# A change to a kernel

A Trainium2 kernel in raw Bass. Each change is traced through the code before it is run; then its result is given, and at the end why.

## The inputs

From the reference program:

~~~python
kernel_name = 'mk_pixart_resid_d1_seqx_r2_c351b1'
~~~

The reference program's inputs, by name, type and shape:

~~~text
x: float32 [8, 512, 512]
ctx_1024: float32 [8, 512, 512]
condB_pt: float32 [8]
_lenS2: int32 [8]
L0_xcond_W_a: float32 [512, 512]
L0_xcond_W_c: float32 [512, 1024]
L0_ffn_slot_init: float32 [64, 512]
L0_ffn_w1: float32 [1024, 256]
L0_ffn_b1: float32 [256]
L0_ffn_w2: float32 [256, 64]
L0_ffn_b2: float32 [64]
L0_ffn_tau: float32 [1]
L0_ffn_Wih: float32 [1536, 512]
L0_ffn_Whh: float32 [1536, 512]
L0_ffn_bih: float32 [1536]
L0_ffn_bhh: float32 [1536]
L0_ffn_wq: float32 [512, 128]
L0_ffn_bq: float32 [128]
L0_ffn_wk: float32 [512, 128]
L0_ffn_bk: float32 [128]
L0_ffn_wv: float32 [512, 512]
L0_ffn_bv: float32 [512]
L0_ffn_ln_g: float32 [512]
L0_ffn_ln_b: float32 [512]
L0_ffn_wvp: float32 [512, 512]
L0_ffn_bvp: float32 [512]
L0_ffn_wo: float32 [512, 512]
L0_ffn_bo: float32 [512]
~~~

## The kernel

This version passes the check below. Parts that the changes do not touch are left out, as marked.

~~~python
from contextlib import ExitStack
import concourse.bass as bass
from concourse import mybir
import numpy as np
F32, F32R, I32 = mybir.dt.float32, mybir.dt.float32r, mybir.dt.int32
ALU, ACT, AX = mybir.AluOpType, mybir.ActivationFunctionType, mybir.AxisListType
P = 128
NB, T, D = 8, 512, 512
KC = D // P
TPB = T // P
NT = NB * TPB
NPAIR = NB // 2
NS, TOPK = 64, 8
DQ, DH = D // 4, D // 2
HC = DH // P
GC = 3 * KC
REACH = 16.0
DEV = 128.0
WIN = 34
UNI, WS = WIN, WIN + 2
WG = 3
NG = -(-NB // WG)
WP = WG * WS
MASKED = 1.0e30
EPS = 1e-5
VECS = (("b1", HC), ("bih", GC), ("bhh", GC), ("bq", 1), ("bk", 1), ("ln_g", KC), ("ln_b", KC), ("bvp", KC))
SLOTS = NB * NS
HALF = D // 2
XW = HALF + 2
# ... lines 30 to 33 left out
TOPK_STEP = [TPB * b + 9 for b in range(NB - 1)] + [TPB * NB + 5]
SLOT_STEP = [TPB * b + 12 for b in range(NB)]
# ... lines 36 to 44 left out
def wait(eng, sem, value):
    if value > 0:
        eng.wait_ge(sem, value)
def live(t, lo=0, hi=NT):
    return lo <= t < hi
def program(nc, d):
# ... lines 51 to 56 left out
    def place(name, shape, dt, where):
        size = int(np.prod(shape[1:])) * 4
        at = cursor[where]
# ... lines 60 to 62 left out
    X = place("X", [P, NT, 2, XW], F32, "x")
# ... lines 64 to 71 left out
    GW_hi = place("GW_hi", [P, KC, WS + D], F32R, "a1")
    GW_lo = place("GW_lo", [P, KC, WS + D], F32R, "a1")
    EW3 = place("EW3", [WP, NB, D], F32R, "a1")
# ... lines 75 to 95 left out
    th = place("th", [P, D], F32, "a2")
# ... lines 97 to 101 left out
    hT_hi = place("hT_hi", [P, 2, KC, P], F32R, "a2")
    hT_lo = place("hT_lo", [P, 2, KC, P], F32R, "a2")
# ... lines 104 to 109 left out
    Wc2_raw = place("Wc2_raw", [P, KC, D], F32, "early")
    w1_raw = place("w1_raw", [P, KC, DH], F32, "early")
    w1b = place("w1b", [P, KC, DH], F32, "early")
# ... lines 113 to 122 left out
    at = place("at", [P, NPAIR, P], F32, "b2")
# ... lines 124 to 145 left out
    alT = place("alT", [P, NPAIR * TPB, P], F32, "keep")
    region("c4", cursor["keep"])
    SV = place("SV", [P, NPAIR, D], F32, "c4")
    siT = place("siT", [P, KC, SLOTS], F32, "keep")
# ... lines 150 to 153 left out
    ident = place("ident", [P, P], F32, "keep")
    ones = place("ones", [P, P], F32, "keep")
    first = place("first", [P, P], F32R, "keep")
    region("cm", cursor["keep"])
    cmean = place("cmean", [P, P], F32, "cm")
    A2 = place("A2", [P, 2, TPB, 2 * NS], F32, "keep")
    slotT = place("slotT", [P, KC, NS], F32, "keep")
    w2s = place("w2s", [P, HC, NS], F32, "keep")
    rows = place("rows", [P, D], F32, "keep")
    madd_r = place("madd_r", [P, NB * WS], F32R, "keep")
    bpr = rows[32:33, :]
    def small(name, cols, dt=F32, rows=P):
        return place(name, [rows, cols], dt, "keep")
    neghalf, half = small("neghalf", 4), small("halfmask", 2)
    st1, mr1 = small("st1", 6), place("mr1", [P, 4, 2], F32, "keep")
# ... lines 169 to 175 stand in the diff
    m8 = place("m8", [P, TPB, 8], F32, "keep")
    lgs, lsub, kept = (place(n, [P, TPB, NS], F32, "keep") for n in ("lgs", "lsub", "kept"))
    ksum, krec, kr = small("ksum", TPB), small("krec", TPB), small("kr", TPB)
    den, rden, sin = small("den", 1), small("rden", 1), small("sin", HALF)
    b2s = small("b2s", NS)
    hb, slotmean, itau, brz = small("hb", HC), small("slotmean", KC), small("itau", 1), small("brz", GC)
    wsum, wneg = small("wsum", KC), small("wneg", KC)
    nmax4, asum4, arec4 = (small(n, NPAIR) for n in ("nmax4", "asum4", "arec4"))
    stb, mrb, veb = (small(n, w) for n, w in (("stb", 6), ("mrb", 2), ("veb", 1)))
    vecs = small("vecs", sum(n for _, n in VECS))
    starts = np.cumsum([0] + [n for _, n in VECS]).tolist()
    b1, bih, bhh, bq, bk, lng, lnb, bvp = (vecs[:, a:a + n] for a, (_, n) in zip(starts, VECS))
# ... lines 188 to 207 left out
    EW_lo = place("EW_lo", [WP, NG, D], F32R, "ew")
    encf = place("encf", [P, TPB, P], F32, "ew")
    region("ew", cursor["ew"])
    ridx = place("ridx", [1, NB * WS], F32, "ew")
    assert cursor["ew"] <= persist_start + NPAIR * TPB * P * 4 + KC * SLOTS * 4
    region("c2", at_of("xhT"))
    OST = 8
    ost = place("ost", [P, OST, D], F32, "c2")
    region("c7", at_of("xT") + 2 * SLOTS * 4)
    stage = place("stage", [P, 2, TPB, P], F32, "c7")
# ... lines 218 to 231 stand in the diff
        return a.rearrange("p (h n) -> p h n", h=2)
    def dev_of(t):
        return X[:, t, 0, HALF + 1:HALF + 2]
    sems = {}
    def S(name):
        if name not in sems:
            sems[name] = ctx.enter_context(nc.semaphore("s_" + name))
        return sems[name]
    def bc(ap, n, axis):
        shape = list(ap.shape)
        return ap.unsqueeze(axis).broadcast_to(shape[:axis] + [n] + shape[axis:])
    def late(buf):
        return buf[:, 0, :].rearrange("p (c b s) -> p c b s", c=KC, s=NS)
    def mm3(pe, out, w_hi, w_lo, m_hi, m_lo, start, stop):
        pe.matmul(out, w_hi, m_hi, start=start, stop=False)
        pe.matmul(out, w_lo, m_hi, start=False, stop=False)
        return pe.matmul(out, w_hi, m_lo, start=False, stop=stop)
# ... lines 249 to 251 left out
    def chunks(name, lo=0, n=KC):
# ... lines 253 to 255 left out
    def _(sp):
        def x_load(t):
            sp.dma_start(tile_x(t), x_v[:, t, :, :]).then_inc(S(f"x_in{t % 4}"), 16)
        def xT_load(t):
            sp.dma_start(xT[:, t % 4, :, :], xT_v[:, :, t * P:(t + 1) * P]).then_inc(S(f"xT_in{t % 4}"), 16)
        for dst, src in ((win[:, :], d["win"]), (winrow[:, :], d["winrow"]), (leni[:, :], d["len"])):
            sp.dma_start(dst, src).then_inc(S("in_win"), 16)
# ... lines 263 to 266 left out
        sp.dma_start(Wc1T[:, :, :], chunks("WcT")).then_inc(S("in_wc1"), 16)
        sp.dma_start(Wc2_raw[:, :, :], chunks("WcT", KC)).then_inc(S("in_wc2"), 16)
# ... lines 269 to 271 left out
        sp.dma_start(w1_raw[:, :, :], chunks("w1")).then_inc(S("in_w1"), 16)
        sp.dma_start(w1b[:, :, :], chunks("w1", KC)).then_inc(S("in_w1"), 16)
        sp.dma_start(WvpT[:, :, :], chunks("WvpT")).then_inc(S("in_wo"), 16)
        sp.dma_start(Wo[:, :, :], chunks("wo")).then_inc(S("in_wo"), 16)
        sp.dma_start(WhhT[:, :, :], chunks("WhhT")).then_inc(S("in_whh"), 16)
        sp.wait_ge(S("flag"), 1)
        f = sp.value_load(flag[0:1, 0:1], min_val=0, max_val=NB)
        with sp.If(f > 0):
            with sp.Fori(0, NB * KC) as i:
                sp.wait_ge(S("u_read"), i + 1)
                b, c = i // KC, i % KC
                src = d["enc"].rearrange("(b l p) (c n) -> p b c l n", p=P, l=TPB, c=KC)
                sp.dma_start(encf[:, :, :], src[:, bass.ds(b, 1), bass.ds(c, 1), :, :]).then_inc(S("u_in"), 16)
        sp.wait_ge(S("ew"), 2 * NG)
        for bb in range(WG):
            for k, part in enumerate((EW_hi, EW_hi, EW_lo)):
                n = min(NG, -(-(NB - bb) // WG))
                sp.dma_start(EW3[k * WS:(k + 1) * WS, bb:bb + WG * (n - 1) + 1:WG, :].bitcast(F32),
                             part[bb * WS:(bb + 1) * WS, 0:n, :].bitcast(F32)).then_inc(S(f"ew3_{bb}"), 16)
        for t in range(4, NT):
            if t == 4:
                sp.wait_ge(S("g_mm"), KC)
            if t == 7:
                sp.wait_ge(S("ew_mm"), NG)
            if t == 11:
# ... lines 297 to 302 stand in the diff
        sp.wait_ge(S("cx"), NT)
        for c in range(KC):
            part = slice(3 * c * P, 3 * (c + 1) * P)
            sp.dma_start(WihT[:, :, part], chunks("WihT")[:, :, part]).then_inc(S(f"in_wih{c}"), 16)
        sp.dma_start(Wq[:, :, :], chunks("wq")).then_inc(S("in_qk"), 16)
        sp.dma_start(Wk[:, :, :], chunks("wk")).then_inc(S("in_qk"), 16)
        sp.dma_start(Wv[:, :, :], chunks("wv")).then_inc(S("in_v"), 16)
        sp.dma_start(bvr[:, :], d["bv"].broadcast_to([P, D])).then_inc(S("in_v"), 16)
        sp.dma_start(blockmask[:, :], d["blockmask"]).then_inc(S("in_v"), 16)
        for t in range(NT):
            sp.wait_ge(S("o"), t + 1)
            sp.dma_start(o_v[:, t, :], ost[:, t % OST, :]).then_inc(S(f"out{t % OST}"), 16)
        for i in range(OST):
            sp.wait_ge(S(f"out{i}"), 16 * (NT // OST))
    @block.gpsimd
    def _(pool):
        done = [0]
        def link(ins):
            done[0] += 1
            ins.then_inc(S("scale"), 1)
            pool.wait_ge(S("scale"), done[0])
        pool.memset(ident[:, :], 0.0).then_inc(S("zero"), 1)
        pool.memset(first[:, :].bitcast(F32), 0.0).then_inc(S("zero"), 1)
# ... lines 326 to 328 left out
        pool.memset(madd_r[:, :].bitcast(F32), 0.0).then_inc(S("const"), 1)
        pool.memset(cmean[:, :], -1.0 / D).then_inc(S("const"), 1)
# ... lines 331 to 339 left out
        for g in range(NG):
            pool.indirect_dma_start(encw[:, g, :], None, d["enc"],
                                    bass.IndirectOffsetOnAxis(ap=rowi[0:WP, g:g + 1], axis=0)).then_inc(S("encw"), 16)
        def keys(b):
            at = slice(b * WS, (b + 1) * WS)
            pool.tensor_copy(GW_hi[:, :, 0:WS], G_hi[:, :, at]).then_inc(S("keys"), 1)
            pool.tensor_copy(GW_lo[:, :, 0:WS], G_lo[:, :, at]).then_inc(S("keys"), 1)
        def scales1(t, n=2):
            pool.wait_ge(S("ag1"), t + n)
            c = slice(t % 4, t % 4 + n)
            wait(pool, S("sd1"), t // 2)
            link(pool.tensor_scalar(ve1[:, 0:n], mr1[:, c, 1], EPS, None, ALU.add))
            link(pool.tensor_tensor(rr1[:, c], ve1[:, 0:n], neghalf[:, 0:n], ALU.pow))
            pool.tensor_tensor(sd1[:, c], ve1[:, 0:n], rr1[:, c], ALU.mult).then_inc(S("sd1"), 1)
        def low_x(t):
            pool.wait_ge(S("hh"), t + 1)
            pool.tensor_tensor(hT_lo[:, t % 2, :, :], xT[:, t % 4, :, :], hT_hi[:, t % 2, :, :].bitcast(F32),
                               ALU.subtract).then_inc(S("hl"), 1)
        def residual(r):
            pool.wait_ge(S("th"), r + 1)
            pool.tensor_tensor(tile_x(r), tile_x(r), halves(th[:, :]), ALU.add).then_inc(S("x2"), 1)
        def scales2(r):
            pool.wait_ge(S("ag2"), r + 1)
            wait(pool, S("ms2"), r)
            link(pool.tensor_scalar(ve2[:, :], mr2[:, 1:2], EPS, None, ALU.add))
            pool.tensor_tensor(r2all[:, r:r + 1], ve2[:, :], neghalf[:, 0:1], ALU.pow).then_inc(S("rs2"), 1)
            pool.wait_ge(S("rs2"), r + 1)
            wait(pool, S("xn"), r)
            pool.tensor_scalar(nm2[:, :], mr2[:, 0:1], r2all[:, r:r + 1], -1.0, ALU.mult, ALU.mult).then_inc(S("nm2"), 1)
            link(pool.tensor_tensor(mr2[:, 1:2], ve2[:, :], r2all[:, r:r + 1], ALU.mult))
            pool.tensor_copy(X[:, r, :, HALF:XW], bc(mr2[:, :], 2, 1)).then_inc(S("ms2"), 1)
        def step(s):
# ... lines 372 to 379 stand in the diff
                scales1(s + 2)
            if s % TPB == TPB - 1 and live(s // TPB + 1, 0, NB):
# ... lines 382 to 387 stand in the diff
        for s in range(NT + 1):
            step(s)
        for c in range(KC):
            pool.wait_ge(S("gn"), c + 1)
            wait(pool, S("snt"), c - 1)
            pool.tensor_tensor(gd[:, c % 2, 0:EN].rearrange("p (b s) -> p b s", s=NS), bc(slotT[:, c, :], EB, 1),
                               gn[:, c % 2, 0:EN].rearrange("p (b s) -> p b s", s=NS), ALU.subtract).then_inc(S("gd"), 1)
        pool.wait_ge(S("gn"), 2 * KC)
        pool.wait_ge(S("snt"), KC)
        for b in range(NB - EB):
            pool.tensor_tensor(late(gd)[:, :, b, :], slotT[:, :, :], late(gn)[:, :, b, :], ALU.subtract).then_inc(S("gd"), 1)
# ... lines 399 to 402 left out
        for g in range(NPAIR):
            for par in range(2):
                pool.wait_ge(S("al_hi"), 2 * g + par + 1)
                pool.tensor_tensor(al_lo[:, par, :, :], stage[:, par, :, :], al_hi[:, par, :, :].bitcast(F32),
                                   ALU.subtract).then_inc(S("al_lo"), 1)
    @block.vector
    def _(v):
        count = {}
        def link(ins, name):
            count[name] = count.get(name, 0) + 1
            ins.then_inc(S(name), 1)
            v.wait_ge(S(name), count[name])
        def stats1(t):
            v.wait_ge(S(f"x_in{t % 4}"), 16 * (t // 4 + 1))
            wait(v, S("ag1"), t)
            link(v.bn_stats(st1[:, :], tile_x(t)), "stat")
            wait(v, S("sd1"), (t - 4) // 2 + 1)
            v.bn_aggr(mr1[:, t % 4, :], st1[:, :]).then_inc(S("ag1"), 1)
# ... lines 421 to 455 left out
        for c in range(KC):
            v.wait_ge(S("encT"), c + 1)
            v.tensor_copy(encWT[:, c, :], banks[c][:, 0:NG * WP]).then_inc(S("encWT"), 1)
        v.wait_ge(S("encWT"), KC)
        v.wait_ge(S("gall"), 1)
        with v.If(f > 0):
            v.sem_inc(S("u_out"), 1)
            with v.Fori(0, NB * KC) as i:
                v.wait_ge(S("u_mm"), i + 1)
                v.tensor_copy(encWT[:, bass.ds(i % KC, 1), bass.ds((i // KC) * WS + UNI, 1)],
                              bc(banks[7][:, 0:1], 1, 1)).then_inc(S("u_out"), 1)
# ... lines 467 to 474 left out
        link(v.tensor_scalar(b2s[:, :], b2s[:, :], itau[:, :], None, ALU.mult), "rt")
        link(v.tensor_reduce(slotmean[:, :], slotT[:, :, :], AX.X, ALU.add), "rt")
        v.tensor_scalar(slotmean[:, :], slotmean[:, :], 1.0 / NS, None, ALU.mult).then_inc(S("slotmean"), 1)
        link(v.tensor_tensor(brz[:, 0:2 * KC], bih[:, 0:2 * KC], bhh[:, 0:2 * KC], ALU.add), "rt")
        link(v.tensor_copy(brz[:, 2 * KC:], bhh[:, 2 * KC:]), "rt")
        stats1(1)
        stats1(2)
        for c in range(KC):
            v.wait_ge(S("g_mm"), c + 1)
            src = banks[4 + c][:, 0:NB * WS]
# ... lines 485 to 491 stand in the diff
        link(v.tensor_scalar(gw[0:WP, :], gw[0:WP, :], geo[:, 1:2], None, ALU.max), "rt")
        for g in range(NG):
            v.wait_ge(S("ew_mm"), g + 1)
            link(v.tensor_scalar(EW_hi[:, g, :], banks[4 + g][0:WP, :], gw[0:WP, g:g + 1], None, ALU.mult), "ew")
# ... lines 496 to 502 stand in the diff
        g3 = lambda a: a.rearrange("p (j s) -> p j s", s=NS)
        b3 = lambda a: a.rearrange("p (b s) -> p b s", s=NS)
        def early_slots(s):
            if s in RZ_AT:
                c = RZ_AT.index(s)
                w = c % 2
                wait(v, S("snt"), c - 1)
                for gate, (dst, name) in enumerate(((gr, "gr_in"), (gz, "gz_in"))):
                    v.wait_ge(S("gi"), 3 * c + gate + 1)
                    v.tensor_tensor(b3(dst[:, w, 0:EN]), b3(RING[gate][:, 0:EN]),
                                    bc(ghT[:, gate * KC + c, :], EB, 1), ALU.add).then_inc(S(name), 1)
            if s in N_AT:
# ... lines 515 to 520 left out
                v.tensor_tensor(gn[:, w, 0:EN], RING[2][:, 0:EN], gn[:, w, 0:EN], ALU.add).then_inc(S("gn_in"), 1)
            if s in NEW_AT:
# ... lines 523 to 527 left out
                v.scalar_tensor_tensor(SnT[:, c, 0:EN], gz[:, w, 0:EN], 0.5, gn[:, w, 0:EN], ALU.mult, ALU.add).then_inc(S("snt"), 1)
        def extras(s):
            if s == BIAS_STEP + 1:
                v.wait_ge(S("bp_mm"), 1)
                v.tensor_tensor(bpr, H1[32:33, :], bpr, ALU.add).then_inc(S("bp"), 1)
            if s == GATES_STEP + GATES_A:
                v.wait_ge(S("gh_mm"), GATES_A)
                v.tensor_tensor(ghT[:, 0:8, :], g3(SI[:, :]), bc(brz[:, 0:8], NS, 2), ALU.add).then_inc(S("gh"), 1)
            if s == GATES_STEP + GATES_A + 1:
                v.wait_ge(S("gh_mm"), GATES_A + 1)
                link(v.tensor_tensor(ghT[:, 8:12, :], g3(SI[:, 0:256]), bc(brz[:, 8:12], NS, 2), ALU.add), "rt")
                v.tensor_scalar(ghT[:, 8:12, :], ghT[:, 8:12, :], 0.5, None, ALU.mult).then_inc(S("gh"), 1)
        def low_xh(r):
            v.wait_ge(S("xhh"), r + 1)
            dst = slice(r % TPB * P, r % TPB * P + P)
            v.tensor_tensor(xhT_lo[:, :, dst], trX[:, :].rearrange("p (c n) -> p c n", c=KC),
# ... lines 544 to 552 stand in the diff
            wait(v, S("ms2"), r)
            v.bn_aggr(mr2[:, :], st2[:, :]).then_inc(S("ag2"), 1)
# ... lines 555 to 568 stand in the diff
                for q in range(TPB):
                    v.max(m8[:, q, :], lgs[:, q, :]).then_inc(S("m8"), 1)
            if part == 1:
                v.wait_ge(S("m8"), TPB * (b + 1))
                v.tensor_tensor(lsub[:, :, :], lgs[:, :, :], bc(m8[:, :, 0], NS, 2), ALU.subtract).then_inc(S("ls"), 1)
                for q in range(TPB):
                    v.match_replace(kept[:, q, :], m8[:, q, :], lgs[:, q, :], -3.0e38).then_inc(S("mr"), 1)
            if part == 2:
# ... lines 577 to 584 left out
                wait(v, S("si"), TPB * (b - 2))
                if b // 2 >= 2:
                    v.wait_ge(S("tt"), b // 2 - 1)
                v.tensor_tensor(A2[:, b // 2 % 2, :, par * NS:(par + 1) * NS], kept[:, :, :], bc(kr[:, :], NS, 2),
                                ALU.mult).then_inc(S("a2"), 1)
        def slot_inputs(b):
            v.wait_ge(S("si"), TPB * (b + 1))
            link(v.tensor_scalar(den[:, :], SI[:, HALF + 1:XW], 1e-8, None, ALU.add), "top")
            link(v.reciprocal(rden[:, :], den[:, :]), "top")
            wait(v, S("st"), b)
# ... lines 595 to 613 stand in the diff
                    if TOPK_STEP[b] + part == s:
# ... lines 615 to 620 stand in the diff
        for gate, (dst, name) in enumerate(((gr, "gr_in"), (gz, "gz_in"))):
            v.wait_ge(S("gi_late"), gate + 1)
            v.wait_ge(S("snt"), KC)
            for b in range(NB - EB):
                v.tensor_tensor(late(dst)[:, :, b, :], l4(LATE[gate])[:, :, b, :], ghT[:, gate * KC:(gate + 1) * KC, :],
                                ALU.add).then_inc(S(name), 1)
        v.wait_ge(S("gr"), KC + 1)
        for b in range(NB - EB):
            link(v.scalar_tensor_tensor(late(gn)[:, :, b, :], late(gr)[:, :, b, :], 1.0, ghT[:, 2 * KC:3 * KC, :],
                                        ALU.add, ALU.mult), "zl")
        v.wait_ge(S("gi_late"), 3)
        v.tensor_tensor(gn[:, 0, :], LATE[2], gn[:, 0, :], ALU.add).then_inc(S("gn_in"), 1)
        v.wait_ge(S("in_v"), 48)
        def scores(lo, hi, n):
# ... lines 635 to 637 left out
            v.tensor_reduce(nmax4[:, lo:hi], sc[:, lo:hi, :], AX.X, ALU.max, negate=True).then_inc(S("smx"), 1)
        def weights(lo, hi, n):
            v.wait_ge(S("sex"), hi)
            link(v.reciprocal(arec4[:, lo:hi], asum4[:, lo:hi]), "soft")
            v.tensor_tensor(at[:, lo:hi, :], at[:, lo:hi, :], bc(arec4[:, lo:hi], P, 2), ALU.mult).then_inc(S("satt"), 1)
        def weights_turned(lo, hi, n):
            v.wait_ge(S("satT"), n)
            v.tensor_copy(atT[:, lo:hi, :], s3(banks[4])[:, lo:hi, :]).then_inc(S("atT"), 1)
        def values(g):
            v.wait_ge(S("v"), g + 1)
            v.tensor_tensor(V[:, g, :], VB[g % 2], bvr[:, :], ALU.add).then_inc(S("vs"), 1)
# ... lines 649 to 708 left out
    def _(act):
        done = [0]
        def link(ins):
            done[0] += 1
            ins.then_inc(S("act_prep"), 1)
            act.wait_ge(S("act_prep"), done[0])
# ... lines 715 to 719 left out
        act.activation(gw[0:WP, :], wcl[0:WP, :], ACT.Exp, scale=-1.0 / DEV).then_inc(S("gw"), 1)
# ... lines 721 to 726 left out
        for c in range(KC):
            act.activation(WaT[:, c, :], WaT[:, c, :], ACT.Identity, bias=wneg[:, c:c + 1]).then_inc(S("wa"), 1)
        def high_x(t):
            act.wait_ge(S(f"xT_in{t % 4}"), 16 * (t // 4 + 1))
            wait(act, S("gwd"), t - 1)
            act.copy(hT_hi[:, t % 2, :, :], xT[:, t % 4, :, :]).then_inc(S("hh"), 1)
        def early_slots(s):
            if s in RZ_AT:
                c = RZ_AT.index(s)
                for buf, name in ((gr, "gr"), (gz, "gz")):
                    act.wait_ge(S(name + "_in"), c + 1)
                    act.activation(buf[:, c % 2, 0:EN], buf[:, c % 2, 0:EN], ACT.Tanh, scale=0.5).then_inc(S(name), 1)
            if s in N_AT:
                c = N_AT.index(s)
                act.wait_ge(S("gn_in"), c + 1)
                act.activation(gn[:, c % 2, 0:EN], gn[:, c % 2, 0:EN], ACT.Tanh,
                               bias=bih[:, 2 * KC + c:2 * KC + c + 1]).then_inc(S("gn"), 1)
        def high_xh(r):
            act.wait_ge(S("t2"), r + 1)
            b, h = r // TPB, r % TPB // 2
            wait(act, S("w1"), 4 * (b - 1) + 2 * h + 2 if b else 0)
            dst = slice(r % TPB * P, r % TPB * P + P)
            act.copy(xhT_hi[:, :, dst], trX[:, :].rearrange("p (c n) -> p c n", c=KC)).then_inc(S("xhh"), 1)
# ... lines 750 to 761 stand in the diff
            act.activation(halves(xh[:, :]), tile_x(r), ACT.Identity, bias=nm2[:, :], scale=r2all[:, r:r + 1]).then_inc(S("xn"), 1)
# ... lines 763 to 769 stand in the diff
                wait(act, S("lg"), b)
                for o in range(HC):
# ... lines 772 to 799 stand in the diff
                act.copy(Wp[:, s, :], HB[s % 2]).then_inc(S("wp"), 1)
# ... lines 801 to 806 stand in the diff
            for i, (dst, bias) in enumerate(((qT, bq), (kT, bk))):
                act.wait_ge(S("qk"), n + i + 1)
                act.activation(dst[:, lo:hi], banks[i][:, lo:hi], ACT.Identity, bias=bias[:, :]).then_inc(S("qkT"), 1)
        def exps(lo, hi, n):
            act.wait_ge(S("smx"), n)
            for g in range(lo, hi):
                act.activation(at[:, g, :], sc[:, g, :], ACT.Exp, bias=nmax4[:, g:g + 1],
                               accum_out=asum4[:, g:g + 1]).then_inc(S("sex"), 1)
        for buf, name in ((gr, "gr"), (gz, "gz")):
            act.wait_ge(S(name + "_in"), KC + NB - EB)
            act.activation(buf[:, 0, :], buf[:, 0, :], ACT.Tanh, scale=0.5).then_inc(S(name), 1)
        act.wait_ge(S("gn_in"), KC + 1)
        for c in range(KC):
            act.activation(gn[:, 0, c * LN:(c + 1) * LN], gn[:, 0, c * LN:(c + 1) * LN], ACT.Tanh,
                           bias=bih[:, 2 * KC + c:2 * KC + c + 1]).then_inc(S("gn"), 1)
        query_key(0, EN, 0)
        act.wait_ge(S("bp_all"), 1)
        act.copy(bpb[:, :], VB[1]).then_inc(S("bpb"), 1)
        act.wait_ge(S("snt"), KC + 1)
        act.copy(Wp_hi[:, :, :], Wp[:, :, :]).then_inc(S("yhi"), 1)
# ... lines 827 to 829 left out
        def turned_y(g):
            act.wait_ge(S("ytr"), g + 1)
            wait(act, S("sv_mm"), g - 1)
            for c in range(KC):
                act.activation(ynT[:, g % 2, c, :], banks[g % 2][:, c * P:(c + 1) * P], ACT.Identity,
                               bias=lnb[:, c:c + 1], scale=lng[:, c:c + 1]).then_inc(S("ynT"), 1)
# ... lines 836 to 840 left out
        def alpha_tiles(g, par):
            b = 2 * g + par
            wait(act, S("oc"), TPB * (b - 1))
            act.activation(stage[:, par, :, :], alT[:, TPB * g:TPB * (g + 1), :], ACT.Copy,
                           scale=half[:, par:par + 1]).then_inc(S("stage"), 1)
# ... lines 846 to 865 left out
    def _(pe):
        pe.wait_ge(S("flag"), 1)
        f = pe.value_load(flag[0:1, 0:1], min_val=0, max_val=NB)
        pe.wait_ge(S("ident"), 1)
# ... lines 870 to 889 left out
        pe.wait_ge(S("wa"), KC)
        for c in range(KC):
            for k in range(KC):
                last = pe.matmul(banks[4 + c][:, 0:NB * WS], WaT[:, k, c * P:(c + 1) * P], encWT[:, k, 0:NB * WS],
                                 start=k == 0, stop=k == KC - 1)
# ... lines 895 to 901 stand in the diff
            pe.wait_ge(S("g_lo"), g + 1)
            for k in range(KC):
                last = pe.matmul(banks[4 + g][0:WP, :], encWT[:, k, g * WP:(g + 1) * WP], Wc1T[:, k, :],
                                 start=k == 0, stop=k == KC - 1)
            last.then_inc(S("ew_mm"), 1)
        pe.wait_ge(S("in_w1"), 32)
# ... lines 908 to 914 stand in the diff
            if s < KC:
                if s == 0 and not late:
                    pe.wait_ge(S("in_wo"), 32)
                    pe.wait_ge(S("ew"), 2 * NG)
                wait(pe, S("wp"), s - 1)
                half_k = KC // 2
                for k in range(half_k * late, half_k * (late + 1)):
                    last = pe.matmul(HB[s % 2], WvpT[:, k, s * P:(s + 1) * P], Wo[:, k, :], start=k == 0, stop=k == KC - 1)
                if late:
                    last.then_inc(S("wp_mm"), 1)
            if s == BIAS_STEP and late:
                pe.wait_ge(S("wp"), KC)
                for k in range(KC):
                    last = pe.matmul(H1[32:33, :], bvp[:, k:k + 1], Wo[:, k, :], start=k == 0, stop=k == KC - 1)
                last.then_inc(S("bp_mm"), 1)
            if GATES_STEP <= s <= GATES_STEP + GATES_A and late:
                i = s - GATES_STEP
                if i == 0:
                    pe.wait_ge(S("in_whh"), 16)
                n = 2 * KC // GATES_A if i < GATES_A else KC
                if i == GATES_A:
                    pe.wait_ge(S("gh"), 1)
                for g in range(n):
                    j = (i * n if i < GATES_A else 2 * KC) + g
                    at = j * NS % BANK
                    for k in range(KC):
                        last = pe.matmul(SI[:, at:at + NS], WhhT[:, k, j * P:(j + 1) * P], slotT[:, k, :],
                                         start=k == 0, stop=k == KC - 1)
                last.then_inc(S("gh_mm"), 1)
        def early_gates(s):
            for i in range(GC):
                if EARLY_AT[i] == s:
                    c, gate = i // 3, i % 3
                    pe.wait_ge(S(f"in_wih{c}"), 16)
                    if i == 0:
                        pe.wait_ge(S("siv"), EB)
                        pe.wait_ge(S("th"), NT)
                        pe.wait_ge(S("xl"), NT)
# ... lines 953 to 958 left out
        def first_layer(s, part):
            for b in range(NB):
                if s in W1_STEP[b]:
                    n = W1_STEP[b].index(s)
                    h, o = n // HC, n % HC
                    if not part:
                        pe.wait_ge(S("w1s"), 2)
                        pe.wait_ge(S("xl"), TPB * b + 2 * h + 2)
                        if b == 0:
                            pe.wait_ge(S("wp"), KC)
                            pe.wait_ge(S("hb"), 1)
# ... lines 970 to 975 stand in the diff
                                   c == 0, c == KC - 1)
                    if part:
                        last.then_inc(S("w1"), 1)
        def logits(b):
            pe.wait_ge(S("ge"), 4 * (b + 1))
            wait(pe, S("lgs"), b)
            for q in range(TPB):
                for o in range(HC):
                    last = pe.matmul(LG[:, q * NS:(q + 1) * NS], h1T[:, o, q * P:(q + 1) * P], w2s[:, o, :],
                                     start=o == 0, stop=o == HC - 1)
            last.then_inc(S("lg"), 1)
        def slot_sums(b, q):
            if q == 0:
                pe.wait_ge(S("a2"), b + 1)
                pe.wait_ge(S("gh"), 2)
                wait(pe, S("sin"), b)
            pe.wait_ge(S("ms2"), TPB * b + q + 1)
            al = A2[:, b // 2 % 2, q, b % 2 * NS:(b % 2 + 1) * NS]
            for h in range(2):
                last = pe.matmul(SI[h * NS:(h + 1) * NS, 0:XW], al, X[:, TPB * b + q, h, :], start=q == 0, stop=q == TPB - 1)
# ... lines 996 to 1063 stand in the diff
        pe.wait_ge(S("split"), 3)
        pe.wait_ge(S("mask"), 1)
        for s in range(STEPS):
            step(s)
        def query_key(lo, hi):
            for n, W in enumerate((Wq, Wk)):
                for k in range(KC):
                    last = pe.matmul(banks[n][:, lo:hi], W[:, k, :], SnT[:, k, lo:hi], start=k == 0, stop=k == KC - 1)
# ... lines 1072 to 1099 left out
        def y_turned(g):
# ... lines 1101 to 1103 left out
            for c in range(KC):
                last = pe.transpose(banks[g % 2][:, c * P:(c + 1) * P], yn[:, g % 2, c * P:(c + 1) * P], ident[:, :])
            last.then_inc(S("ytr"), 1)
        def values_of(g):
            pe.wait_ge(S("ylo"), g + 2)
            if g > 1:
                pe.wait_ge(S("sv"), g - 1)
            for c in range(KC):
                last = mm3(pe, VB[g % 2], ynT_hi[:, g % 2, c, :], ynT_lo[:, g % 2, c, :], Wp_hi[:, c, :], Wp_lo[:, c, :],
                           c == 0, c == KC - 1)
# ... lines 1114 to 1121 stand in the diff
                    last = pe.matmul(LATE[gate][:, c * LN:(c + 1) * LN], WihT[:, k, (3 * c + gate) * P:(3 * c + gate + 1) * P],
                                     siT[:, k, EN:], start=k == 0, stop=k == KC - 1)
            last.then_inc(S("gi_late"), 1)
        pe.wait_ge(S("snt"), KC)
        pe.wait_ge(S("in_qk"), 32)
        query_key(0, EN)
# ... lines 1128 to 1212 left out
~~~

## The check

Each version is built for the chip and then run in the instruction-level simulator with its race detector on. The run must end, and the outputs must be finite and agree with the reference within bounds. A version can fail by a data race, a semaphore race, a deadlock, NaN or inf, wrong values, a read of memory that it has not written, or a refusal by the build. The simulator fills memory that was never written with NaN and refuses most reads of bytes that still belong to an earlier tile.

## Change 1, to the kernel above

~~~diff
--- before.py
+++ after.py
@@ -169,7 +169,7 @@
     ve1, rr1, sd1 = small("ve1", 2), small("rr1", 4), small("sd1", 4)
     st2, mr2, ve2, nm2 = small("st2", 6), small("mr2", 2), small("ve2", 1), small("nm2", 1)
     r2all = small("r2all", NT)
-    negmax, nmr, e, ev, esum, erec = (small("negmax", 1), small("nmr", 1), small("e", WS), small("ev", WS),
+    negmax, nmr, e, ev, esum, erec = (small("negmax", 1), small("nmr", 1), small("e", WS), small("ev", 1),
                                       small("esum", 1), small("erec", 1))
     stack = small("stack", WP)
     aTs = small("aTs", P, F32R)
@@ -218,14 +218,16 @@
     BANK = 512
     psum = ctx.enter_context(nc.psum_tensor("psum", [P, 8 * BANK], F32))
     banks = [psum[:, i * BANK:(i + 1) * BANK] for i in range(8)]
-    trS, trX, OA, OB, H0, H1, LG, SI = banks
+    H0, H1, trX, SI = banks[4:]
     HB = (H0, H1)
-    CB = (OA, H0, H1, SI)
-    RING = (OA, OB, trX)
-    LATE, YB, VB = (H0, H1, SI), (H1, SI), (OB, LG)
+    LG = H1[:, 0:TPB * NS]
+    CB = (banks[2], H0, H1, SI)
+    RING = (banks[2], banks[3], banks[1])
+    LATE, YB, VB = (H0, H1, SI), (H1, SI), (banks[3], banks[6])
     SC = BANK - HALF - WS
-    OUT = psum[:, 3 * BANK - HALF:3 * BANK + HALF]
-    ATC = TPB * NS
+    OA, OB = (banks[0], banks[2]), (banks[1], banks[3])
+    OUT = [psum[:, (2 * w + 1) * BANK - HALF:(2 * w + 1) * BANK + HALF] for w in range(2)]
+    AT = [OB[w][0:WP, HALF:HALF + P] for w in range(2)]
     def tile_x(t):
         return X[:, t, :, 0:HALF]
     def halves(a):
@@ -297,6 +299,7 @@
                 sp.wait_ge(S("wp"), KC)
             if t == 19:
                 sp.wait_ge(S("gh_mm"), GATES_A + 1)
+            sp.wait_ge(S("ag1"), t - 3)
             x_load(t)
             sp.wait_ge(S("hl"), t - 3)
             xT_load(t)
@@ -372,8 +375,8 @@
             r = s - 1
             if live(r):
                 residual(r)
-            if live(s + 1):
-                low_x(s + 1)
+            if live(s + 2):
+                low_x(s + 2)
             if live(r):
                 scales2(r)
             if s % 2 == 0 and live(s + 2):
@@ -382,6 +385,7 @@
                 pool.wait_ge(S("sc"), s + 1)
                 keys(s // TPB + 1)
         low_x(0)
+        low_x(1)
         scales1(0)
         pool.wait_ge(S("g_lo"), KC)
         keys(0)
@@ -485,7 +489,7 @@
             link(v.tensor_copy(G_hi[:, c, :], src), "g")
             v.tensor_tensor(G_lo[:, c, :], src, G_hi[:, c, :].bitcast(F32), ALU.subtract).then_inc(S("g_lo"), 1)
         v.wait_ge(S("wm_mm"), 1)
-        link(v.tensor_tensor(Wc2_raw[:, :, :], Wc2_raw[:, :, :], bc(trS[:, :], KC, 1), ALU.add), "split")
+        link(v.tensor_tensor(Wc2_raw[:, :, :], Wc2_raw[:, :, :], bc(banks[0], KC, 1), ALU.add), "split")
         link(v.tensor_copy(GW_hi[:, :, WS:], Wc2_raw[:, :, :]), "split")
         link(v.tensor_tensor(GW_lo[:, :, WS:], Wc2_raw[:, :, :], GW_hi[:, :, WS:].bitcast(F32), ALU.subtract), "split")
         v.wait_ge(S("gw"), 1)
@@ -496,7 +500,7 @@
             link(v.scalar_tensor_tensor(EW_lo[:, g, :], banks[4 + g][0:WP, :], gw[0:WP, g:g + 1],
                                         EW_hi[:, g, :].bitcast(F32), ALU.mult, ALU.subtract), "ew")
         v.wait_ge(S("hb_mm"), 1)
-        v.tensor_tensor(hb[:, :], trX[:, 0:HC], b1, ALU.add).then_inc(S("hb"), 1)
+        v.tensor_tensor(hb[:, :], banks[3][:, 0:HC], b1, ALU.add).then_inc(S("hb"), 1)
         v.wait_ge(S("in_w1"), 32)
         link(v.tensor_copy(w1_hi[:, :, :], w1_raw[:, :, :]), "w1s")
         link(v.tensor_tensor(w1_lo[:, :, :], w1_raw[:, :, :], w1_hi[:, :, :].bitcast(F32), ALU.subtract), "w1s")
@@ -544,9 +548,9 @@
                             xhT_hi[:, :, dst].bitcast(F32), ALU.subtract).then_inc(S("xl"), 1)
         def scores_max(s):
             v.wait_ge(S("sc"), s + 1)
-            link(v.tensor_reduce(negmax[:, :], OA[:, SC:SC + WS], AX.X, ALU.max, negate=True), "soft")
+            link(v.tensor_reduce(negmax[:, :], OA[s % 2][:, SC:SC + WS], AX.X, ALU.max, negate=True), "soft")
             v.wait_ge(S("sd1"), s // 2 + 1)
-            v.tensor_tensor(nmr[:, :], negmax[:, :], rr1[:, s % 4:s % 4 + 1], ALU.mult).then_inc(S("nmr"), 1)
+            v.tensor_scalar(nmr[:, :], negmax[:, :], rr1[:, s % 4:s % 4 + 1], None, ALU.mult).then_inc(S("nmr"), 1)
         def stats2(r):
             v.wait_ge(S("x2"), r + 1)
             link(v.bn_stats(st2[:, :], tile_x(r)), "stat")
@@ -555,14 +559,14 @@
         def weights_of(s):
             v.wait_ge(S("ex"), s + 1)
             link(v.reciprocal(erec[:, :], esum[:, :]), "soft")
-            link(v.tensor_scalar(ev[:, :], e[:, :], erec[:, :], sd1[:, s % 4:s % 4 + 1], ALU.mult, ALU.mult), "soft")
+            link(v.tensor_scalar(ev[:, :], erec[:, :], sd1[:, s % 4:s % 4 + 1], None, ALU.mult), "soft")
             wait(v, S("at"), s)
             st = stack[:, :].rearrange("p (a n) -> p a n", a=3)
-            link(v.tensor_copy(st[:, 0:3:2, :].bitcast(F32R), bc(ev[:, :], 2, 1)), "soft")
-            v.tensor_tensor(st[:, 1, :], ev[:, :], st[:, 0, :], ALU.subtract).then_inc(S("al"), 1)
+            link(v.tensor_scalar(st[:, 0:3:2, :].bitcast(F32R), bc(e[:, :], 2, 1), ev[:, :], None, ALU.mult), "soft")
+            v.scalar_tensor_tensor(st[:, 1, :], e[:, :], ev[:, :], st[:, 0, :], ALU.mult, ALU.subtract).then_inc(S("al"), 1)
         def logits_out(b):
             v.wait_ge(S("lg"), b + 1)
-            v.tensor_tensor(lgs[:, :, :], g3(LG[:, 0:TPB * NS]), bc(b2s[:, :], TPB, 1), ALU.add).then_inc(S("lgs"), 1)
+            v.tensor_tensor(lgs[:, :, :], g3(LG), bc(b2s[:, :], TPB, 1), ALU.add).then_inc(S("lgs"), 1)
         def topk(b, part):
             if part == 0:
                 v.wait_ge(S("lgs"), b + 1)
@@ -595,19 +599,16 @@
             v.tensor_scalar(sin[:, :], SI[:, 0:HALF], SI[:, HALF:HALF + 1], rden[:, :],
                             ALU.subtract, ALU.mult).then_inc(S("sin"), 1)
         def step(s):
-            extras(s)
-            if live(s + 3):
-                stats1(s + 3)
-            if live(s - 2):
-                low_xh(s - 2)
+            if live(s - 3):
+                low_xh(s - 3)
             if s in TOPK_STEP:
                 logits_out(TOPK_STEP.index(s))
             if live(s):
                 scores_max(s)
-            if live(s - 1):
-                stats2(s - 1)
-            if live(s):
                 weights_of(s)
+            if live(s + 3):
+                stats1(s + 3)
+            extras(s)
             early_slots(s)
             for b in range(NB):
                 for part in range(3):
@@ -615,6 +616,8 @@
                         topk(b, part)
                 if SLOT_STEP[b] + TPB - 1 == s:
                     slot_inputs(b)
+            if live(s - 1):
+                stats2(s - 1)
         for s in range(STEPS):
             step(s)
         l4 = lambda a: a.rearrange("p (c b s) -> p c b s", c=KC, s=NS)
@@ -750,12 +753,12 @@
         def exp_of(s):
             act.wait_ge(S("nmr"), s + 1)
             wait(act, S("al"), s)
-            act.activation(e[:, :], OA[:, SC:SC + WS], ACT.Exp, bias=nmr[:, :], scale=rr1[:, s % 4:s % 4 + 1],
+            act.activation(e[:, :], OA[s % 2][:, SC:SC + WS], ACT.Exp, bias=nmr[:, :], scale=rr1[:, s % 4:s % 4 + 1],
                            accum_out=esum[:, :]).then_inc(S("ex"), 1)
         def turned_weights(s):
             act.wait_ge(S("at"), s + 1)
             wait(act, S("cx"), s)
-            act.copy(aTs[0:WP, :], LG[0:WP, ATC:ATC + P]).then_inc(S("as"), 1)
+            act.copy(aTs[0:WP, :], AT[s % 2]).then_inc(S("as"), 1)
         def norm2(r):
             act.wait_ge(S("nm2"), r + 1)
             wait(act, S("t2"), r)
@@ -763,7 +766,7 @@
         def tanh_of(s):
             act.wait_ge(S("cx"), s + 1)
             wait(act, S("x2"), s)
-            act.activation(th[:, :], OUT[:, :], ACT.Tanh, scale=rr1[:, s % 4:s % 4 + 1]).then_inc(S("th"), 1)
+            act.activation(th[:, :], OUT[s % 2], ACT.Tanh, scale=rr1[:, s % 4:s % 4 + 1]).then_inc(S("th"), 1)
         def gelu(b):
             for h in range(2):
                 act.wait_ge(S("w1"), 4 * b + 2 * h + 2)
@@ -772,28 +775,29 @@
                     act.activation(h1T[:, o, h * HT:(h + 1) * HT], HB[h][:, o * HT:(o + 1) * HT], ACT.Gelu,
                                    bias=hb[:, o:o + 1]).then_inc(S("ge"), 1)
         def step(s):
-            if live(s - 2):
-                high_xh(s - 2)
-            if live(s + 1):
-                high_x(s + 1)
+            if live(s - 3):
+                high_xh(s - 3)
+            if live(s - 1):
+                turned_weights(s - 1)
             if live(s):
                 exp_of(s)
+            if live(s - 2):
+                norm2(s - 2)
+            if live(s - 1):
+                tanh_of(s - 1)
+            if live(s + 2):
+                high_x(s + 2)
             for b in range(NB):
+                if SLOT_STEP[b] + TPB == s:
+                    act.wait_ge(S("st"), b + 1)
+                    act.copy(siT[:, :, b * NS:(b + 1) * NS].rearrange("p (h k) s -> p k h s", h=2),
+                             trX[:, 0:HALF].rearrange("p (k h s) -> p k h s", k=2, h=2)).then_inc(S("siv"), 1)
+                if b % 2 and SLOT_STEP[b] + 1 == s:
+                    act.wait_ge(S("tt"), b // 2 + 1)
+                    act.copy(alT[:, b // 2 * TPB:(b // 2 + 1) * TPB, :], trX.rearrange("p (q n) -> p q n", q=TPB)).then_inc(S("te"), 1)
                 if TOPK_STEP[b] + 1 == s:
                     act.wait_ge(S("ls"), b + 1)
                     act.activation(lsub[:, :, :], lsub[:, :, :], ACT.Exp).then_inc(S("ek"), 1)
-                if SLOT_STEP[b] + TPB == s:
-                    act.wait_ge(S("st"), b + 1)
-                    act.copy(siT[:, :, b * NS:(b + 1) * NS].rearrange("p (h k) s -> p k h s", h=2),
-                             trS[:, 0:HALF].rearrange("p (k h s) -> p k h s", k=2, h=2)).then_inc(S("siv"), 1)
-                if b % 2 and SLOT_STEP[b] + 1 == s:
-                    act.wait_ge(S("tt"), b // 2 + 1)
-                    act.copy(alT[:, b // 2 * TPB:(b // 2 + 1) * TPB, :], trS.rearrange("p (q n) -> p q n", q=TPB)).then_inc(S("te"), 1)
-            if live(s):
-                turned_weights(s)
-                tanh_of(s)
-            if live(s - 1):
-                norm2(s - 1)
             early_slots(s)
             if live(s, 0, KC):
                 act.wait_ge(S("wp_mm"), s + 1)
@@ -801,6 +805,7 @@
             if s in GELU_STEP:
                 gelu(GELU_STEP.index(s))
         high_x(0)
+        high_x(1)
         for s in range(STEPS):
             step(s)
         def query_key(lo, hi, n):
@@ -895,7 +900,7 @@
             last.then_inc(S("g_mm"), 1)
         pe.wait_ge(S("in_wc2"), 16)
         for k in range(KC):
-            last = pe.matmul(trS[:, :], cmean[:, :], Wc2_raw[:, k, :], start=k == 0, stop=k == KC - 1)
+            last = pe.matmul(banks[0], cmean[:, :], Wc2_raw[:, k, :], start=k == 0, stop=k == KC - 1)
         last.then_inc(S("wm_mm"), 1)
         pe.wait_ge(S("in_wc1"), 16)
         for g in range(NG):
@@ -908,7 +913,7 @@
         pe.wait_ge(S("slotmean"), 1)
         for o in range(HC):
             for k in range(KC):
-                last = pe.matmul(trX[:, o:o + 1], w1b[:, k, o * P:(o + 1) * P], slotmean[:, k:k + 1],
+                last = pe.matmul(banks[3][:, o:o + 1], w1b[:, k, o * P:(o + 1) * P], slotmean[:, k:k + 1],
                                  start=k == 0, stop=k == KC - 1)
         last.then_inc(S("hb_mm"), 1)
         def extras(s, late):
@@ -970,6 +975,8 @@
                             if h:
                                 pe.wait_ge(S("bp"), 1)
                         wait(pe, S("ge"), 4 * (b - 1) + 2 * h + 2 if b else 0)
+                        if h:
+                            wait(pe, S("lgs"), b)
                     for c in range(2 * part, 2 * part + 2):
                         last = mm3(pe, HB[h][:, o * HT:(o + 1) * HT], w1_hi[:, c, o * P:(o + 1) * P], w1_lo[:, c, o * P:(o + 1) * P],
                                    xhT_hi[:, c, h * HT:(h + 1) * HT], xhT_lo[:, c, h * HT:(h + 1) * HT],
@@ -996,68 +1003,82 @@
             last.then_inc(S("si"), 1)
         def turn_alpha(b, q):
             if b % 2 and q == 1:
-                pe.wait_ge(S("siv"), b)
+                wait(pe, S("siv"), b)
                 for i in range(TPB):
-                    last = pe.transpose(trS[:, i * P:(i + 1) * P], A2[:, b // 2 % 2, i, :], ident[:, :])
+                    last = pe.transpose(trX[:, i * P:(i + 1) * P], A2[:, b // 2 % 2, i, :], ident[:, :])
                 last.then_inc(S("tt"), 1)
         def turn_slots(b):
             pe.wait_ge(S("sin"), b + 1)
-            wait(pe, S("siv"), b)
             wait(pe, S("te"), (b + 1) // 2)
             for k in range(2):
-                last = pe.transpose(trS[:, k * P:(k + 1) * P], sin[:, k * P:(k + 1) * P], ident[:, :])
+                last = pe.transpose(trX[:, k * P:(k + 1) * P], sin[:, k * P:(k + 1) * P], ident[:, :])
             last.then_inc(S("st"), 1)
         def score(s):
             hi, lo = hT_hi[:, s % 2, :, :], hT_lo[:, s % 2, :, :]
             pe.wait_ge(S("hl"), s + 1)
-            wait(pe, S("th"), s)
+            wait(pe, S("th"), s - 1)
             if s % TPB == 0:
                 pe.wait_ge(S("keys"), 2 * (s // TPB) + 2)
+            if s == 1:
+                pe.wait_ge(S("hb"), 1)
             for c in range(KC):
-                mm3(pe, OA[:, SC:], hi[:, c, :], lo[:, c, :], GW_hi[:, c, 0:WS + HALF], GW_lo[:, c, 0:WS + HALF],
+                mm3(pe, OA[s % 2][:, SC:], hi[:, c, :], lo[:, c, :], GW_hi[:, c, 0:WS + HALF], GW_lo[:, c, 0:WS + HALF],
                     c == 0, c == KC - 1)
             b = s // TPB
-            pe.matmul(OA[:, SC:SC + WS], first[:, :], madd_r[:, b * WS:(b + 1) * WS], start=False, stop=True,
+            pe.matmul(OA[s % 2][:, SC:SC + WS], first[:, :], madd_r[:, b * WS:(b + 1) * WS], start=False, stop=True,
                       skip_group_check=True).then_inc(S("sc"), 1)
+        def right_half(s):
+            hi, lo = hT_hi[:, s % 2, :, :], hT_lo[:, s % 2, :, :]
             for c in range(KC):
-                last = mm3(pe, OB[:, 0:HALF], hi[:, c, :], lo[:, c, :], GW_hi[:, c, WS + HALF:], GW_lo[:, c, WS + HALF:],
+                last = mm3(pe, OB[s % 2][:, 0:HALF], hi[:, c, :], lo[:, c, :], GW_hi[:, c, WS + HALF:], GW_lo[:, c, WS + HALF:],
                            c == 0, c == KC - 1)
             last.then_inc(S("gwd"), 1)
+        def turn_weights(s):
+            pe.wait_ge(S("al"), s + 1)
+            pe.matmul(AT[s % 2], stack[:, :], ident[:, :], start=False, stop=True, is_transpose=True,
+                      skip_group_check=True).then_inc(S("at"), 1)
+        def context(s):
+            pe.wait_ge(S("as"), s + 1)
+            if s % TPB == 0 and s // TPB < WG:
+                pe.wait_ge(S(f"ew3_{s // TPB}"), 16 * 3)
+            for n, out in enumerate((OA[s % 2][:, BANK - HALF:], OB[s % 2][:, 0:HALF])):
+                last = pe.matmul(out, aTs[0:WP, :], EW3[0:WP, s // TPB, n * HALF:(n + 1) * HALF], start=False,
+                                 stop=True, skip_group_check=True)
+            last.then_inc(S("cx"), 1)
         def step(s):
             if live(s):
                 score(s)
+            if live(s - 1):
+                turn_weights(s - 1)
+            if live(s):
+                right_half(s)
+            if live(s - 1):
+                context(s - 1)
             for b in range(NB):
-                if SLOT_STEP[b] + TPB == s:
+                q = s - SLOT_STEP[b]
+                if live(q, 0, TPB):
+                    slot_sums(b, q)
+            turns = [b for b in range(NB) if s == SLOT_STEP[b] + TPB or (b % 2 and s == SLOT_STEP[b] + 1)]
+            if turns:
+                wait(pe, S("xl"), min(s - 2, NT))
+            for b in turns:
+                if s == SLOT_STEP[b] + TPB:
                     turn_slots(b)
-                if live(s - SLOT_STEP[b], 0, TPB):
-                    turn_alpha(b, s - SLOT_STEP[b])
+                else:
+                    turn_alpha(b, 1)
             extras(s, 0)
             first_layer(s, 0)
-            if live(s):
-                pe.wait_ge(S("al"), s + 1)
-                if s in TOPK_STEP:
-                    pe.wait_ge(S("lgs"), TOPK_STEP.index(s) + 1)
-                wait(pe, S("as"), s)
-                pe.transpose(LG[0:WP, ATC:ATC + P], stack[:, :], ident[:, :]).then_inc(S("at"), 1)
             first_layer(s, 1)
-            if live(s):
-                pe.wait_ge(S("as"), s + 1)
-                if s % TPB == 0 and s // TPB < WG:
-                    pe.wait_ge(S(f"ew3_{s // TPB}"), 16 * 3)
-                for n, out in enumerate((OA[:, BANK - HALF:], OB[:, 0:HALF])):
-                    last = pe.matmul(out, aTs[0:WP, :], EW3[0:WP, s // TPB, n * HALF:(n + 1) * HALF], start=False,
-                                     stop=True, skip_group_check=True)
-                last.then_inc(S("cx"), 1)
             for b in range(NB):
-                if live(s - SLOT_STEP[b], 0, TPB):
-                    slot_sums(b, s - SLOT_STEP[b])
                 if LOGIT_STEP[b] == s:
                     logits(b)
             extras(s, 1)
             early_gates(s)
-            if live(s - 1):
-                pe.wait_ge(S("xn"), s)
-                wait(pe, S("xl"), s - 1)
+            if live(s - 2):
+                pe.wait_ge(S("xn"), s - 1)
+                wait(pe, S("xl"), s - 2)
+                wait(pe, S("siv"), len([b for b in range(NB) if SLOT_STEP[b] + TPB <= s]))
+                wait(pe, S("te"), len([b for b in range(1, NB, 2) if SLOT_STEP[b] + 1 <= s]))
                 for c in range(KC):
                     last = pe.transpose(trX[:, c * P:(c + 1) * P], xh[:, c * P:(c + 1) * P], ident[:, :])
                 last.then_inc(S("t2"), 1)
@@ -1114,8 +1135,8 @@
             last.then_inc(S("sv_mm"), 1)
         pe.wait_ge(S("te"), NPAIR)
         pe.wait_ge(S("bp"), 1)
+        pe.wait_ge(S("siv"), NB)
         pe.matmul(VB[1], ones[32:33, :], bpr, start=True, stop=True).then_inc(S("bp_all"), 1)
-        pe.wait_ge(S("siv"), NB)
         for gate in range(3):
             for c in range(KC):
                 for k in range(KC):
~~~

### Trace

1. Hunks in order.
- `ev` shrinks to one column.
- Banks are remapped: H0=4, H1=5, trX=6, SI=7; LG becomes `H1[:, 0:256]`; OA=(0,2), OB=(1,3); OUT and AT are indexed by parity.
- SP adds `ag1` before `x_load`. Pool runs `low_x` two tiles ahead.
- The mean matmul stays in bank 0; the `hb` matmul and read move to bank 3.
- DVE: scores read `OA[s % 2]`, `nmr` uses `tensor_scalar`, the weight arithmetic is refactored, and the step is reordered with low_xh(s-3).
- ACT: turned_weights, tanh and norm2 lag, and trS reads become trX.
- PE: `lgs` wait in first_layer, turns into trX, score split from right_half, turn_weights, lagged context, transposes for tile s-2. `siv` moves before `bp_all`.

2. PSUM geometry. SC = 512-256-36 = 220, so a score writes columns 220..511, 292 wide, matching WS+HALF. OUT[0] is columns 256..767 (banks 0 and 1); OUT[1] is 1280..1791 (banks 2 and 3). AT is OB columns 256..383, clear of the right half at 0..255.

3. Does the setup leave data in these banks? score(0) takes bank 0, whose mean is read by the split, and PE waits `split` 3. right_half(0) takes bank 1, no longer used by `hb`. score(1) takes bank 2 and right_half(1) takes bank 3; `if s == 1: pe.wait_ge(S("hb"), 1)` covers the `hb` read. Bank 6 is first used for trX at step 2, after `ew` 2*NG at step 0.

4. `ev`: [P,1] = erec*sd1, linked. Then st0 and st2 = e*ev rounded to F32R, linked; st1 = e*ev - st0. Shapes [P,2,36] agree and the scalars are [P,1]. `al` fires on the last reader of `e`, and exp_of(s) waits `al` s. `wait(v, S("at"), s)` guards stack: turn_weights(s-1) sits in PE step s and needs only `al` s, from DVE step s-1. No cycle.

5. Does the transpose with start=False add to old data, or destroy the right half? For tile 5, right_half(5) starts in bank 3 with `start` at c==0 over 128 partitions. The Trainium skill's PSUM page says such a start clears the written-bits of the whole bank in those quadrants. Columns 256..383 are therefore clear when turn_weights(5) writes, so it overwrites. It clears nothing, so context(5) still accumulates on columns 0..255. The operand is fp32, so the page's warning about 1- and 2-byte transposes clearing bits does not apply. Shape [108,128] from stack [128,108] is right.

6. Parity reuse. score(7) writes bank 2 after `th` 6, which means tanh(5) finished. That tanh followed cx(5), which followed `as` 6, which followed at(5). Both OA and OB of that parity are thus free. During right_half(7) in bank 3, DVE and ACT read bank 2 for scores. ACT reads AT[0] in bank 1 for tile 6, and context(6) waits `as` 7.

7. hT: high_x(s+2) waits `gwd` s+1. At s=0 tile 2 needs gwd 1, from right_half(0), issued before any wait on tile 2. Tiles 0 and 1 are preloaded. low_x(1) now precedes the `g_lo` wait; high_x(1) on ACT stays at the same place in its queue. Whether hT_lo slot 1 overlays a setup buffer lies in omitted region lines.

8. rr1/sd1: Pool step s writes slots of tiles s+2 and s+3, formerly s-2 and s-1. tanh(s-1) reads rr1 in ACT step s; Pool ran `residual(s-1)` first, waiting `th` s. weights_of(s-1) read sd1 before stats1(s+3), whose `ag1` s+4 Pool awaits. stats1(5) waits sd1 1//2+1 = 1, correct for tile 1. The reuse is covered.

9. One step round for a cycle, s=8. PE: score(8), turn(7), right_half(8), context(7). ACT: high_xh(5) on t2 6 from PE step 7, turned(7), exp(8), norm2(6) on nm2 7 from Pool step 7, tanh(7), high_x(10). Pool: residual(7), low_x(10), scales2(7) on ag2 8. DVE: low_xh(5), scores, weights, stats1(11), extras, stats2(7). PE ends with transposes of tile 6 on xn 7. SP's x_load(11) needs ag1 8, already given. Every wait points back.

10. trX sharing. turn_slots(0) at s=16 waits xl 14, tile 13, the last tile in trX. turn_alpha(1) at s=17 waits xl 15 and siv 1. At s=16, tile 14's transposes wait siv 1; at s=17, tile 15's wait te 1. turn_slots(1) at s=20 needs te 1. At s=44, min(42,32)=32. The ACT copies precede nothing PE still awaits in reverse.

11. LG inside H1. logits(b) waits `ge` 4(b+1), so H1 has been read. The next writer, first_layer(b+1) with h=1, waits `lgs` b+1. logits_out(0) comes near the head of DVE step 9. Before LATE writes H1, `siv` 8 implies a2 8 and so lgs 8.

12. Can later `xl` stall first_layer? Tile 4b+3 is now transposed at the end of PE step 4b+5, so an h=1 entry at 4b+5 would hang. W1_STEP is omitted. For b=0 the first entry waits `wp` KC, whose fourth matmul comes in the late extras of step 3, after first_layer. So entry 0 is at least 4; entries are distinct, so in increasing order the third is at least 6. A regular four-step schedule is then safe: tile 3's xl comes at the head of DVE step 6. The other blocks' entries cannot be read.

13. early_gates waits xl NT, now from DVE step 34. LN = 512/4 = 128 gives EB = 6; `siv` 6 comes at step 36, so the gates start no earlier and no cycle closes. They use banks 1..3 after th NT.

14. DVE `extras` moved after stats1(s+3). slot_sums(0,0) at PE step 12 waits `gh` 2, bounding the gate steps by 12. stats1 then touches tile 15 at most, before x_load(19) waits `gh_mm`. slot_sums at 4b+12 needs a2 from DVE step 4b+11 and sin from the same step, both earlier.

15. Tail: `bp_all` writes bank 6, now trX; `te` NPAIR and the moved `siv` NB precede it.

16. No printed line yields a fault. The riskiest new access is the unstarted transpose in OB's bank, closed by right_half's `c == 0` start and `as` before context. The remaining risk is the omitted schedule tables and region overlays. A pass is expected.

Verdict before the run: it passes the check (chance of passing: 80 in 100).

### Result

The version passed the check. It also gave the right result on a Trainium2 chip.

## Why change 1 passed

A near version failed with a data race:

~~~text
PsumBankConflict: PSUM bank conflict (core 0): Activation READ(psum) and the earlier PE WRITE(psum) both use PSUM bank 6, partitions 0-31, and nothing orders them: the earlier instruction is PE instruction #1737 and engine Activation is only synchronized with PE instructions through #1736.
Prior Instruction I-5836 :  PE Matmult wait:S[s_bp]>=1 out=[dt.float32@psum_set+3072:[[4096, 128], [1, 512]]] in=[dt.float32@rows_116_set+16384:[[512, 1], [1, 512]], dt.float32@ones_110_set+4096:[[128, 1], [1, 128]]] start_tensor_calc=True stop_tensor_calc=True tile_size=(32, 128) tile_position=(32, 0)  update:S[s_bp_all]++1
[cut]
~~~

From that version to this one:

~~~diff
--- before.py
+++ after.py
@@ -1036,5 +1036,6 @@
         def turn_weights(s):
             pe.wait_ge(S("al"), s + 1)
-            pe.transpose(AT[s % 2], stack[:, :], ident[:, :]).then_inc(S("at"), 1)
+            pe.matmul(AT[s % 2], stack[:, :], ident[:, :], start=False, stop=True, is_transpose=True,
+                      skip_group_check=True).then_inc(S("at"), 1)
         def context(s):
             pe.wait_ge(S("as"), s + 1)
@@ -1135,6 +1136,6 @@
         pe.wait_ge(S("te"), NPAIR)
         pe.wait_ge(S("bp"), 1)
+        pe.wait_ge(S("siv"), NB)
         pe.matmul(VB[1], ones[32:33, :], bpr, start=True, stop=True).then_inc(S("bp_all"), 1)
-        pe.wait_ge(S("siv"), NB)
         for gate in range(3):
             for c in range(KC):
~~~

The easiest place to break is the `bp_all` matmul after the step loop. It writes `VB[1]`, bank 6. In the earlier kernel bank 6 was LG, while the slot turns and ACT's `siT` copies used bank 0, so the order of `siv` and `bp_all` did not matter. The change makes bank 6 `trX`, and the last `siT` copy (step 44, `siv` 8) reads it there. `te` NPAIR covers ACT's work only up to the last `alT` copy, at step 41, and `bp` is older still. Only `pe.wait_ge(S("siv"), NB)`, now placed before the matmul, orders the write behind that read.

The near version had this wait after the matmul. Its message names the matmul by `s_bp` and `s_bp_all`, offset 3072 = 6 × 512, and an unordered Activation read of bank 6. The reader is likely the last `siT` copy; its text is cut. The message states the rule: two engines in one bank with nothing ordering them. The PSUM page says the same of bank × quadrant and says the hardware raises an error instead of stalling.

The other risk is the weight turn sharing OB's bank with the open right half. It holds because fp32 `start=False` clears no written-bits, so `context` adds onto the right half.

The trace in hindsight. The forecast was right. Step 15 decided it: bank 6 is now `trX`, and the moved `siv` NB wait precedes `bp_all`. It did not spell out that `te` (step 41) leaves the `siv` copy (step 44) uncovered, which is the exact gap. Step 5 settled the turn's written-bits correctly. Steps 7, 12 and 13 rested on left-out region lines, `W1_STEP` and `EARLY_AT`; step 12 also guessed increasing entries. The pass settles those doubts for this build: no overlay fault and no hang on `xl` appeared.

To carry over. When a change gives PSUM banks new roles, list the last reader of each bank under its new name and check that the next writer on another engine is ordered behind that reader, for instance by a wait on its semaphore or on one that implies it, including writers placed after the main loop.
